# A change to a kernel

A Trainium2 kernel in raw Bass. Each change is traced through the code before it is run; then its result is given, and at the end why.

## The inputs

The reference program's inputs, by name, type and shape:

~~~text
x: float32 [3125, 128]
src: int32 [50000]
dst: int32 [50000]
edge_type_16: int32 [50000]
L0_gnn_eps: float32 [1]
L0_gnn_W1: float32 [128, 128]
L0_gnn_b1: float32 [128]
L0_gnn_W2: float32 [128, 128]
L0_gnn_b2: float32 [128]
L1_gnn_bases: float32 [8, 128, 128]
L1_gnn_coefficients: float32 [16, 8]
L1_gnn_w_self: float32 [128, 128]
~~~

## The kernel

This version passes the check below.

~~~python
import numpy as np
import concourse.bass as bass
from concourse import mybir
from contextlib import ExitStack
F32 = mybir.dt.float32
F16 = mybir.dt.float16
BF16 = mybir.dt.bfloat16
I32 = mybir.dt.int32
ALU = mybir.AluOpType
ACT = mybir.ActivationFunctionType
AX = mybir.AxisListType
N_NODES, N_EDGES, D, N_REL, N_BASES = 3125, 50000, 128, 16, 8
P = 128
TILES = 25
NP = N_NODES // TILES
DIV_MUL, DIV_SHIFT = 5243, 17
BUCKETS = -(-TILES // 2)
WIDE = 2 * NP
EC = 400
EP = N_EDGES // EC
SORTS = [(0, 0, 144, 13, 3), (0, 144, 256, 11, 4), (1, 0, 400, 5, 9)]
COLS = [cols for _, _, cols, _, _ in SORTS]
GROUP = [group for *_, group, _ in SORTS]
GROUPS = [groups for *_, groups in SORTS]
RING = [a * b for a, b in zip(GROUP, GROUPS)]
MOST = [(EP * cols + BUCKETS * (P - 1)) // P for cols in COLS]
ROUNDS = [-(-most // ring) for most, ring in zip(MOST, RING)]
CHUNKS = [rounds * ring for rounds, ring in zip(ROUNDS, RING)]
CHUNKS_BEFORE = [sum(CHUNKS[:s]) for s in range(3)]
COLS_BEFORE = [sum(COLS[:s]) for s in range(3)]
WIDEST = max(CHUNKS)
HOTS = [13, 22, 9]
assert all(ring % hots == 0 for ring, hots in zip(RING, HOTS))
GROW = [-(-group // 4) * 4 for group in GROUP]
BATCH = 8
BATCH_BUFS = 2
BESIDE_ROUNDS = [0, 3, 6]
ALONE_ROUND = [0, 0, 3]
PER_ROUND = [0] + [COLS[s] // (BATCH * BESIDE_ROUNDS[s]) // BATCH_BUFS * BATCH_BUFS for s in (1, 2)]
ALONE = [COLS[s] // BATCH - BESIDE_ROUNDS[s] * PER_ROUND[s] for s in range(3)]
BATCHES_BEFORE = [c // BATCH for c in COLS_BEFORE]
assert all(n % BATCH_BUFS == 0 for n in PER_ROUND) and all(c % BATCH == 0 for c in COLS)
BIG = 1000.0
PARTS_OF = 3
BANK = 512
BT = BANK // D
NBANK = -(-TILES // BT)
SPLIT = 112
EPS = 1e-5
ACT_FIRST = 5
BASES_FIRST = 4
Z_LAG = 4
def build(nc, x, src, dst, etype, eps, W1, b1, W2, b2, bases, coef, w_self, out):
    ctx = ExitStack()
    with ctx:
        def sb(name, shape, dt):
            return ctx.enter_context(nc.sbuf_tensor(name, shape, dt))
        def sem(name):
            return ctx.enter_context(nc.semaphore(name))
        h_table = nc.dram_tensor("h_table", [N_NODES, PARTS_OF * D], BF16).ap()
        z_table = nc.dram_tensor("z_table", [N_NODES * N_REL, D], F32).ap()
        iota_i = sb("iota_i", [P, BANK], I32)
        pidx_i = sb("pidx_i", [P, 4], I32)
        iota_f = sb("iota_f", [P, BANK], F32)
        iota_h = sb("iota_h", [P, BANK], F16)
        iota_run = sb("iota_run", [P, P, BATCH], F16)
        pidx = sb("pidx", [P, 4], F32)
        ident = sb("ident", [P, P], F32)
        before = sb("before", [P, P], F32)
        ones = sb("ones", [P, P], F32)
        zeros_h = sb("zeros_h", [P, P], F16)
        w1_sb = sb("w1_sb", [D, D], F32)
        w2_sb = sb("w2_sb", [D, D], F32)
        ws_sb = sb("ws_sb", [D, D], F32)
        wsT = sb("wsT", [D, D], F32)
        b1_sb = sb("b1_sb", [D, 1], F32)
        b2_sb = sb("b2_sb", [NP, 1, D], F32)
        eps1 = sb("eps1", [P, 1], F32)
        ident_eps = sb("ident_eps", [P, P], F32)
        coef_sb = sb("coef_sb", [P, N_REL * N_BASES], F32)
        bases_sb = sb("bases_sb", [D, N_BASES, D], F32)
        w_rel = sb("w_rel", [D, N_REL, D], F32)
        ends_i = [sb("dst_i", [EP, EC], I32), sb("src_i", [EP, EC], I32)]
        dst_i, src_i = ends_i
        type_i = sb("type_i", [EP, EC], I32)
        t0 = sb("t0", [EP, EC], I32)
        t1 = sb("t1", [EP, EC], I32)
        low_i = sb("low_i", [EP, EC], I32)
        bucket_h = sb("bucket_h", [EP, EC], F16)
        row_i = sb("row_i", [EP, EC], I32)
        scratch = sb("scratch", [P, BUCKETS * EC // 2], F32)
        member_flat = scratch[0:EP, :].bitcast(BF16)
        s0, s1, s2 = (scratch[:, i * WIDEST:(i + 1) * WIDEST].bitcast(I32) for i in range(3))
        pad_f = scratch[:, 3 * WIDEST:4 * WIDEST]
        spare = sb("spare", [P, 8240], F32)
        pos_i = sb("pos_i", [EP, EC], I32)
        chunk_f = [sb(f"chunk_f{l}", [EP, EC], F32) for l in range(2)]
        place_h = [sb(f"place_h{l}", [EP, EC], F16) for l in range(2)]
        code_a = [sb(f"code_a{l}", [EP, EC], F16) for l in range(2)]
        code_b = [sb(f"code_b{l}", [EP, EC], F32) for l in range(2)]
        count = sb("count", [EP, BUCKETS], F32)
        lower = sb("lower", [EP, BUCKETS], F32)
        adjust = sb("adjust", [EP, BUCKETS], F32)
        need_i = sb("need_i", [P, BUCKETS], I32)
        need_f = sb("need_f", [P, BUCKETS], F32)
        upto = sb("upto", [P, BUCKETS], F32)
        le_scr = sb("le_scr", [P, BUCKETS], F32)
        tile_of = sb("tile_of", [P, 4], F32)
        tile_off = [sb(f"tile_off{s}", [1, ROUNDS[s] * GROUPS[s], GROW[s]], I32) for s in range(3)]
        chunk_hot = sb("chunk_hot", [EP, BATCH_BUFS, BATCH, WIDEST], F16)
        place_hot = sb("place_hot", [EP, BATCH_BUFS, P, BATCH], F16)
        place_val_a = sb("place_val_a", [EP, BATCH_BUFS, P, BATCH], F16)
        place_val_b = sb("place_val_b", [EP, BATCH_BUFS, BATCH, P], F16)
        row_of = [sb(f"row_of{s}", [P, CHUNKS[s]], I32) for s in range(3)]
        key_of = [sb(f"key_of{s}", [P, CHUNKS[s]], F32) for s in range(3)]
        row_stage = sb("row_stage", [P, max(GROUPS), max(GROUP)], I32)
        gathered = sb("gathered", [P, RING[1] * PARTS_OF * D // 2], F32)
        gathered_of = [gathered[:, :].bitcast(BF16).rearrange("p (k j d) -> p k j d", j=PARTS_OF, d=D)] * 2 + [
            gathered[:, 0:RING[2] * D].rearrange("p (k d) -> p k d", d=D)]
        node_hot = sb("node_hot", [P, max(HOTS[1] // 2, HOTS[2]) * WIDE], F32)
        node_hot_of = [node_hot[:, :].bitcast(BF16).rearrange("p (k n) -> p k n", n=WIDE)] * 2 + [
            node_hot[:, 0:HOTS[2] * WIDE].rearrange("p (k n) -> p k n", n=WIDE)]
        x_sb = sb("x_sb", [NP, TILES, D], F32)
        h_sb = sb("h_sb", [NP, TILES, D], F32)
        stats = sb("stats", [NP, TILES, 6], F32)
        mv = sb("mv", [NP, TILES, 2], F32)
        sd = sb("sd", [NP, TILES], F32)
        rstd = sb("rstd", [NP, TILES], F32)
        shift = sb("shift", [NP, TILES], F32)
        row_sum = sb("row_sum", [NP, TILES], F32)
        square_sum = sb("square_sum", [NP, TILES], F32)
        neg_mean = sb("neg_mean", [NP, TILES, 1], F32)
        rstd0 = sb("rstd0", [NP, TILES, 1], F32)
        epsc = sb("epsc", [P, 1], F32)
        w_part = gathered[:, 0:N_REL * D].rearrange("p (r d) -> p r d", d=D)
        h_parts = gathered[0:NP, N_REL * D:N_REL * D + TILES * PARTS_OF * D // 2].bitcast(BF16).rearrange(
            "p (t j d) -> p t j d", j=PARTS_OF, d=D)
        featT = gathered[:, N_REL * D:N_REL * D + TILES * NP]
        rest = spare[0:NP, BUCKETS * COLS[0]:BUCKETS * COLS[0] + TILES * D].rearrange("p (t d) -> p t d", d=D)
        w_part_dve = spare[:, BUCKETS * EC:BUCKETS * EC + N_REL * D].rearrange("p (r d) -> p r d", d=D)
        z_stage = spare[0:NP, 0:4 * 1024].rearrange("p (s n) -> p s n", s=4)
        h2T = spare[:, 4096:4096 + TILES * NP]
        hidT = spare[:, 7224:7724]
        y_sum = spare[0:NP, 7724:7724 + BT * D].rearrange("p (t d) -> p t d", d=D)
        ps = ctx.enter_context(nc.psum_tensor("ps", [P, 8, BANK], F32))
        psf = ps[:, :, :].rearrange("p b c -> p (b c)")
        LASTB = NBANK - 1
        USED = NP
        pre_ps = ps[0:EP, 7, 448:448 + BUCKETS]
        tot_ps = ps[:, 7, 480:480 + BUCKETS]
        room = BANK - USED
        sort_regions = []
        for w in CHUNKS:
            parts = [(0, 0, w, ps[:, 7, 0:w]), (1, 0, min(w, room), ps[:, LASTB, USED:USED + min(w, room)])]
            if w > room:
                parts.append((1, room, w, ps[:, 7, w:w + w - room]))
            sort_regions.append(parts)
        ld_edge, ld_eps, ld_type, ld_x, ld_w, ld_c = sem("ld_edge"), sem("ld_eps"), sem("ld_type"), sem("ld_x"), sem("ld_w"), sem("ld_c")
        iota_done = sem("iota_done")
        consts_done = sem("consts_done")
        v = sem("v")
        a = sem("a")
        count_ready = sem("count_ready")
        prefix_done = sem("prefix_done")
        tileof_ready = sem("tileof_ready")
        tilerow_done = sem("tilerow_done")
        toff_ready = sem("toff_ready")
        place_ready = sem("place_ready")
        batch_ready = sem("batch_ready")
        val_ready = sem("val_ready")
        batch_used = sem("batch_used")
        sorted_read = sem("sorted_read")
        decoded = sem("decoded")
        staged = [[sem(f"staged{l}_{g}") for g in range(GROUPS[l])] for l in range(3)]
        begun = sem("begun")
        got = [[sem(f"got{l}_{g}") for g in range(GROUPS[l])] for l in range(3)]
        nhot_ready = sem("nhot_ready")
        nhot_used = sem("nhot_used")
        var_ready = sem("var_ready")
        sd_ready = sem("sd_ready")
        rstd0_ready = sem("rstd0_ready")
        centred = sem("centred")
        keys_decoded = sem("keys_decoded")
        parts_ready = sem("parts_ready")
        rest_ready = sem("rest_ready")
        eps_ready = sem("eps_ready")
        norm_ready = sem("norm_ready")
        h_ready = sem("h_ready")
        h_stored = sem("h_stored")
        rst_ready = sem("rst_ready")
        featT_ps = sem("featT_ps")
        featT_ready = sem("featT_ready")
        hid_ps = sem("hid_ps")
        hid_ready = sem("hid_ready")
        y_ps = sem("y_ps")
        y_used = sem("y_used")
        h2T_ps = sem("h2T_ps")
        h2T_ready = sem("h2T_ready")
        wsT_ps = sem("wsT_ps")
        wsT_ready = sem("wsT_ready")
        wrel_ready = sem("wrel_ready")
        z_ps = sem("z_ps")
        z_even, z_odd = sem("z_even"), sem("z_odd")
        z_stored = [sem(f"z_stored{s}") for s in range(4)]
        out_ready = sem("out_ready")
        out_stored = sem("out_stored")
        x_rows = x.rearrange("(p t) d -> p t d", t=TILES)
        h_rows = h_table.rearrange("(p t) (j d) -> p t j d", t=TILES, d=D)
        z_rows = z_table.rearrange("(p t r) d -> p t (r d)", t=TILES, r=N_REL)
        out_rows = out.rearrange("(p t) d -> p t d", t=TILES)
        PARTS = ((0, SPLIT), (SPLIT, NP))
        groups = [(BT * g, min(TILES, BT * (g + 1))) for g in range(NBANK)]
        def z_half(n):
            return psf[0:NP, (4 + 2 * (n % 2)) * BANK:(6 + 2 * (n % 2)) * BANK]
        def batches_alone(engine, s, sort_batch, first, last):
            turns = (last - first) // BATCH_BUFS
            if turns:
                with engine.Fori(0, turns) as r:
                    for b in range(BATCH_BUFS):
                        sort_batch(s, r * BATCH_BUFS + (first + b), (BATCHES_BEFORE[s] + first + b) % BATCH_BUFS)
            for b in range(first + turns * BATCH_BUFS, last):
                sort_batch(s, b, (BATCHES_BEFORE[s] + b) % BATCH_BUFS)
        def rounds_beside(engine, s, group_work, sort_batch, between=None):
            mid, per_round, alone = ALONE_ROUND[s + 1], PER_ROUND[s + 1], ALONE[s + 1]
            for r0, r1, taken in ((0, mid, 0), (mid, BESIDE_ROUNDS[s + 1], alone)):
                if r0 == r1:
                    continue
                if taken:
                    batches_alone(engine, s + 1, sort_batch, mid * per_round, mid * per_round + alone)
                    if between:
                        between()
                with engine.Fori(r0, r1) as r:
                    for g in range(GROUPS[s]):
                        group_work(s, g, r)
                        for b in range(g * per_round // GROUPS[s], (g + 1) * per_round // GROUPS[s]):
                            sort_batch(s + 1, r * per_round + (taken + b), (BATCHES_BEFORE[s + 1] + taken + b) % BATCH_BUFS)
        def rounds_rest(engine, s, group_work):
            beside = (BESIDE_ROUNDS + [0])[s + 1]
            if beside < ROUNDS[s]:
                with engine.Fori(beside, ROUNDS[s]) as r:
                    for g in range(GROUPS[s]):
                        group_work(s, g, r)
        block = ctx.enter_context(nc.Block())
        def stage_rows(sp, s):
            sp.wait_ge(decoded, s + 1)
            if s:
                for g in range(GROUPS[s]):
                    sp.wait_ge(nhot_used, CHUNKS_BEFORE[s] - RING[s - 1] + min((g + 1) * GROUP[s], RING[s - 1]) + RING[0])
                    sp.dma_start(row_stage[:, g, 0:GROUP[s]],
                                 row_of[s][:, g * GROUP[s]:(g + 1) * GROUP[s]]).then_inc(staged[s][g], 16)
            with nc.sync.Fori(min(s, 1), ROUNDS[s]) as r:
                for g in range(GROUPS[s]):
                    sp.wait_ge(nhot_used, r * RING[s] + (CHUNKS_BEFORE[s] + (g + 1) * GROUP[s] + RING[0] - RING[s]))
                    sp.dma_start(row_stage[:, g, 0:GROUP[s]],
                                 row_of[s][:, bass.ds(r * RING[s] + g * GROUP[s], GROUP[s])]).then_inc(staged[s][g], 16)
        @block.sync
        def _(sp):
            for t, d in ((dst_i, dst), (src_i, src)):
                sp.dma_start(t[:, :], d.rearrange("(p c) -> p c", c=EC)).then_inc(ld_edge, 16)
            for p0, p1 in PARTS:
                sp.dma_start(x_sb[p0:p1, :, :], x_rows[p0:p1, :, :]).then_inc(ld_x, 16)
            sp.dma_start(coef_sb[:, :], coef.rearrange("(o r) b -> o (r b)", o=1).to_broadcast([P, N_REL * N_BASES])).then_inc(ld_c, 16)
            sp.dma_start(bases_sb[:, :, :], bases.rearrange("b i o -> i b o")).then_inc(ld_c, 16)
            sp.dma_start(eps1[:, :], eps.rearrange("(o d) -> o d", o=1).to_broadcast([P, 1])).then_inc(ld_eps, 16)
            sp.dma_start(type_i[:, :], etype.rearrange("(p c) -> p c", c=EC)).then_inc(ld_type, 16)
            sp.dma_start(w1_sb[:, :], W1).then_inc(ld_w, 16)
            sp.dma_start(w2_sb[:, :], W2).then_inc(ld_w, 16)
            sp.dma_start(ws_sb[:, :], w_self).then_inc(ld_w, 16)
            sp.dma_start(b1_sb[:, :], b1.rearrange("(p o) -> p o", o=1)).then_inc(ld_w, 16)
            sp.dma_start(b2_sb[:, 0, :], b2.rearrange("(o d) -> o d", o=1).to_broadcast([NP, D])).then_inc(ld_w, 16)
            sp.wait_ge(parts_ready, PARTS_OF)
            for p0, p1 in PARTS:
                sp.dma_start(h_rows[p0:p1, :, :, :], h_parts[p0:p1, :, :, :]).then_inc(h_stored, 16)
            stage_rows(sp, 0)
            stage_rows(sp, 1)
            for t in range(TILES):
                for half in range(2):
                    slot = (2 * t + half) % 4
                    if half == 0:
                        sp.wait_ge(z_even, t + 1)
                    else:
                        sp.wait_ge(z_odd, t + 1)
                    for p0, p1 in PARTS:
                        sp.dma_start(z_rows[p0:p1, t, half * 1024:(half + 1) * 1024],
                                     z_stage[p0:p1, slot, :]).then_inc(z_stored[slot], 16)
            stage_rows(sp, 2)
            for g in range(NBANK):
                sp.wait_ge(out_ready, g + 1)
                a0, a1 = groups[g]
                for p0, p1 in PARTS:
                    sp.dma_start(out_rows[p0:p1, a0:a1, :], x_sb[p0:p1, a0:a1, :]).then_inc(out_stored, 16)
            sp.wait_ge(out_stored, 32 * NBANK)
        @block.gpsimd
        def _(pool):
            pool.iota(iota_i[:, :], [[1, BANK]], base=0, channel_multiplier=0).then_inc(iota_done, 1)
            pool.iota(pidx_i[:, :], [[P, 4]], base=0, channel_multiplier=1).then_inc(iota_done, 1)
            def add_bases(b0, b1):
                for b in range(b0, b1):
                    base = bases_sb[:, b:b + 1, :].to_broadcast([D, N_REL, D])
                    share = coef_sb[:, :].rearrange("p (r b) -> p r b", b=N_BASES)[:, :, b:b + 1].to_broadcast([D, N_REL, D])
                    pool.tensor_tensor((w_part if b else w_rel)[:, :, :], base, share, ALU.mult).then_inc(wrel_ready, 1)
                    if b:
                        pool.wait_ge(wrel_ready, 2 * b)
                        pool.tensor_tensor(w_rel[:, :, :], w_rel[:, :, :], w_part[:, :, :], ALU.add).then_inc(wrel_ready, 1)
                        pool.wait_ge(wrel_ready, 2 * b + 1)
            pool.wait_ge(ld_c, 32)
            add_bases(0, 3)
            pool.wait_ge(rstd0_ready, 1)
            pool.tensor_tensor(h_sb[:, :, :], x_sb[:, :, :], neg_mean[:, :, :].to_broadcast([NP, TILES, D]),
                               ALU.add).then_inc(centred, 1)
            pool.wait_ge(centred, 1)
            pool.tensor_tensor(h_sb[:, :, :], h_sb[:, :, :], rstd0[:, :, :].to_broadcast([NP, TILES, D]),
                               ALU.mult).then_inc(centred, 1)
            pool.wait_ge(parts_ready, 1)
            pool.tensor_tensor(rest[:, :, :], h_sb[:, :, :], h_parts[:, :, 0, :], ALU.subtract).then_inc(rest_ready, 1)
            pool.wait_ge(rest_ready, 1)
            pool.tensor_copy(h_parts[:, :, 1, :], rest[:, :, :]).then_inc(parts_ready, 1)
            pool.wait_ge(parts_ready, 2)
            pool.tensor_tensor(h_parts[:, :, 2, :], rest[:, :, :], h_parts[:, :, 1, :], ALU.subtract).then_inc(parts_ready, 1)
            add_bases(3, BASES_FIRST)
            for s in range(3):
                table = h_table if s < 2 else z_table
                if s == 2:
                    for q in range(3):
                        pool.wait_ge(z_stored[q], 32 * ((2 * TILES - q + 3) // 4))
                with nc.gpsimd.Fori(0, ROUNDS[s]) as r:
                    for g in range(GROUPS[s]):
                        if s < 2:
                            pool.wait_ge(h_stored, 32)
                        else:
                            pool.wait_ge(z_stored[3], 32 * ((2 * TILES - 3 + 3) // 4))
                        pool.wait_ge(staged[s][g], r * 16 + 16)
                        pool.sem_inc(begun, 1)
                        for i in range(GROUP[s]):
                            place = gathered_of[s][:, g * GROUP[s] + i]
                            pool.indirect_dma_start(
                                place.rearrange("p j d -> p (j d)") if s < 2 else place, None, table,
                                bass.IndirectOffsetOnAxis(ap=row_stage[:, g, i:i + 1], axis=0)).then_inc(got[s][g], 16)
        @block.scalar
        def _(act):
            done = 0
            def own(ins):
                nonlocal done
                ins.then_inc(a, 1)
                done += 1
                act.wait_ge(a, done)
            act.wait_ge(consts_done, 1)
            act.wait_ge(ld_x, 32)
            for t in range(TILES):
                last = nc.scalar.activation(h_sb[:, t, :], x_sb[:, t, :], ACT.Copy, accum_out=row_sum[:, t:t + 1])
            own(last)
            own(nc.scalar.activation(neg_mean[:, :, 0], row_sum[:, :], ACT.Copy, scale=-1.0 / D))
            for t in range(TILES):
                last = nc.scalar.activation(h_sb[:, t, :], x_sb[:, t, :], ACT.Square, bias=neg_mean[:, t, :],
                                            accum_out=square_sum[:, t:t + 1])
            own(last)
            nc.scalar.activation(sd[:, :], square_sum[:, :], ACT.Sqrt, bias=epsc[0:NP, :], scale=1.0 / D).then_inc(sd_ready, 1)
            def sort_batch(s, batch, buf):
                l, c0, *_ = SORTS[s]
                act.wait_ge(place_ready, batch + (BATCHES_BEFORE[s] + 1))
                for i in range(BATCH):
                    nc.scalar.activation(place_val_b[:, buf, i, :], place_hot[:, buf, :, i], ACT.Copy,
                                         scale=code_b[l][:, bass.ds(batch * BATCH + (c0 + i), 1)]).then_inc(val_ready, 1)
            for b in range(ACT_FIRST):
                sort_batch(0, b, b % BATCH_BUFS)
            act.wait_ge(centred, 2)
            nc.scalar.activation(h_sb[:, :, :], h_sb[:, :, :], ACT.Relu).then_inc(h_ready, 1)
            act.wait_ge(h_ready, 1)
            nc.scalar.copy(h_parts[:, :, 0, :], h_sb[:, :, :]).then_inc(parts_ready, 1)
            batches_alone(nc.scalar, 0, sort_batch, ACT_FIRST, ALONE[0])
            for s in (1, 2):
                batches_alone(nc.scalar, s, sort_batch, 0, COLS[s] // BATCH)
            def z_odd_copies(tiles):
                for t in tiles:
                    n = 2 * t + 1
                    act.wait_ge(z_ps, n + 1)
                    if n >= 4:
                        act.wait_ge(z_stored[n % 4], 32 * (n // 4))
                    nc.scalar.copy(z_stage[:, n % 4, :], z_half(n)).then_inc(z_odd, 1)
            for step in range(NBANK + Z_LAG):
                z_tiles = range(*groups[step - Z_LAG]) if step >= Z_LAG else ()
                g = step
                if 0 <= g < NBANK:
                    act.wait_ge(hid_ps, g + 1)
                    w = (groups[g][1] - groups[g][0]) * NP
                    nc.scalar.activation(hidT[:, 0:w], ps[:, 2, 0:w], ACT.Relu, bias=b1_sb[:, :]).then_inc(hid_ready, 1)
                g = step - 3
                if 0 <= g < NBANK:
                    a0, a1 = groups[g]
                    act.wait_ge(h2T_ps, g + 1)
                    nc.scalar.copy(h2T[:, a0 * NP:a1 * NP], ps[:, g % 2, 0:(a1 - a0) * NP]).then_inc(h2T_ready, 1)
                z_odd_copies(z_tiles[:2])
                g = step - 2
                if 0 <= g < NBANK:
                    act.wait_ge(norm_ready, g + 1)
                    for t in range(*groups[g]):
                        last = nc.scalar.activation(h_sb[:, t, :], x_sb[:, t, :], ACT.Relu, bias=shift[:, t:t + 1],
                                                    scale=rstd[:, t:t + 1])
                    last.then_inc(h_ready, 1)
                z_odd_copies(z_tiles[2:])
                g = step - 1
                if 0 <= g < NBANK:
                    a0, a1 = groups[g]
                    act.wait_ge(var_ready, g + 1)
                    nc.scalar.activation(sd[:, a0:a1], mv[:, a0:a1, 1], ACT.Sqrt, bias=epsc[0:NP, :]).then_inc(sd_ready, 1)
        @block.vector
        def _(dve):
            done = 0
            def own(ins):
                nonlocal done
                ins.then_inc(v, 1)
                done += 1
                dve.wait_ge(v, done)
            V = nc.vector
            dve.wait_ge(iota_done, 2)
            V.tensor_copy(iota_f[:, :], iota_i[:, :])
            V.tensor_copy(iota_h[:, :], iota_i[:, :])
            V.memset(ones[:, :], 1.0)
            V.memset(zeros_h[:, :], 0.0)
            V.memset(epsc[:, :], EPS)
            for l in range(2):
                V.memset(place_h[l][:, :], 0.0)
                V.memset(code_a[l][:, :], 0.0)
            V.tensor_copy(iota_run[:, :, :],
                          iota_i[:, 0:P].rearrange("p (v o) -> p v o", o=1).to_broadcast([P, P, BATCH]))
            own(V.tensor_copy(pidx[:, :], pidx_i[:, :]))
            V.tensor_scalar(ident[:, :], iota_f[:, 0:P], pidx[:, 0:1], None, ALU.is_equal)
            V.tensor_scalar(before[:, :], iota_f[:, 0:P], pidx[:, 0:1], None, ALU.is_gt).then_inc(consts_done, 1)
            def mean_var(a0, a1):
                for t in range(a0, a1):
                    last = V.bn_stats(stats[:, t, :], x_sb[:, t, :])
                own(last)
                for t in range(a0, a1):
                    last = V.bn_aggr(mv[:, t, :], stats[:, t, :])
                last.then_inc(var_ready, 1)
            dve.wait_ge(ld_edge, 32)
            def rank_views(s):
                l, c0, cols, *_ = SORTS[s]
                cs = slice(c0, c0 + cols)
                row = (src_i if l == 0 else row_i)[:, cs]
                member_f = member_flat[:, 0:BUCKETS * cols]
                running_f = spare[0:EP, 0:BUCKETS * cols]
                return l, cs, row, low_i[:, cs], t0[:, cs], t1[:, cs], member_f, running_f
            def rank_count(s):
                l, cs, row, low, scr0, scr1, member_f, running_f = rank_views(s)
                cols = COLS[s]
                key = ends_i[l][:, cs]
                member = member_f.rearrange("p (b c) -> p b c", c=cols)
                running = running_f.rearrange("p (b c) -> p b c", c=cols)
                if l == 1:
                    dve.wait_ge(ld_type, 16)
                    own(V.scalar_tensor_tensor(row, dst_i[:, cs], float(N_REL), type_i[:, cs], ALU.mult, ALU.add))
                own(V.tensor_scalar(scr0, key, float(DIV_MUL), None, ALU.mult))
                own(V.tensor_scalar(low, scr0, DIV_SHIFT, None, ALU.logical_shift_right))
                own(V.scalar_tensor_tensor(scr0, low, -float(TILES), key, ALU.mult, ALU.add))
                V.tensor_scalar(scr1, scr0, 1, None, ALU.bitwise_and)
                own(V.tensor_scalar(scr0, scr0, 1, None, ALU.logical_shift_right))
                own(V.scalar_tensor_tensor(low, scr1, float(NP), low, ALU.mult, ALU.add))
                own(V.tensor_copy(bucket_h[:, cs], scr0))
                for b in range(BUCKETS):
                    last = V.tensor_scalar(member[:, b, :], bucket_h[:, cs], float(b), None, ALU.is_equal)
                own(last)
                own(V.tensor_tensor_scan(running_f, member_f, member_f, 0.0, ALU.add, ALU.bypass))
                V.tensor_copy(count[:, 0:1], running[:, 0, cols - 1:cols])
                V.tensor_tensor(count[:, 1:BUCKETS], running[:, 1:BUCKETS, cols - 1], running[:, 0:BUCKETS - 1, cols - 1],
                                ALU.subtract).then_inc(count_ready, 1)
                dve.wait_ge(prefix_done, s + 1)
                dve.wait_ge(count_ready, s + 1)
                V.tensor_copy(lower[:, :], pre_ps)
                own(V.tensor_scalar(need_i[:, :], tot_ps, float(P - 1), None, ALU.add))
                own(V.tensor_scalar(need_i[:, :], need_i[:, :], 7, None, ALU.logical_shift_right))
                own(V.tensor_copy(need_f[:, :], need_i[:, :]))
                own(V.tensor_tensor_scan(upto[:, :], need_f[:, :], need_f[:, :], 0.0, ALU.add, ALU.bypass))
                for q in range(4):
                    own(V.tensor_scalar(le_scr[:, :], upto[:, :], pidx[:, q:q + 1], 0.0, ALU.is_le, ALU.add,
                                        accum_out=tile_of[:, q:q + 1]))
                V.tensor_scalar(tile_of[:, :], tile_of[:, :], float(BUCKETS - 1), float(2 * D), ALU.min, ALU.mult).then_inc(tileof_ready, 1)
                own(V.tensor_tensor(need_f[:, :], upto[:, :], need_f[:, :], ALU.subtract))
                own(V.scalar_tensor_tensor(adjust[:, :], need_f[0:EP, :], float(P), lower[:, :], ALU.mult, ALU.add))
                own(V.scalar_tensor_tensor(adjust[:, :], adjust[:, :], -1.0, count[:, :], ALU.add, ALU.add))
                own(V.tensor_tensor(adjust[:, :], adjust[:, :], running[:, :, cols - 1], ALU.subtract))
                dve.wait_ge(tilerow_done, s + 1)
                V.tensor_copy(tile_off[s][:, :, 0:GROUP[s]],
                              ps[0:1, 7, 0:CHUNKS[s]].rearrange("p (g i) -> p g i", i=GROUP[s])).then_inc(toff_ready, 1)
            def rank_place(s):
                l, cs, row, low, scr0, scr1, member_f, running_f = rank_views(s)
                spot = pos_i[:, cs]
                member = member_f.rearrange("p (b c) -> p b c", c=COLS[s])
                running = running_f.rearrange("p (b c) -> p b c", c=COLS[s])
                for b in range(BUCKETS):
                    last = V.scalar_tensor_tensor(running[:, b, :], running[:, b, :], adjust[:, b:b + 1], member[:, b, :],
                                                  ALU.add, ALU.mult)
                own(last)
                own(V.tensor_reduce(chunk_f[l][:, cs], running.rearrange("p b c -> p c b"), AX.X, ALU.add))
                own(V.tensor_copy(spot, chunk_f[l][:, cs]))
                V.tensor_scalar(scr0, spot, 7, None, ALU.logical_shift_right)
                own(V.tensor_scalar(scr1, spot, P - 1, None, ALU.bitwise_and))
                V.tensor_copy(chunk_f[l][:, cs], scr0)
                own(V.tensor_copy(place_h[l][:, cs], scr1))
                V.tensor_scalar(scr0, row, 8, 4, ALU.logical_shift_right, ALU.logical_shift_left)
                own(V.tensor_scalar(scr1, low, 4, None, ALU.logical_shift_right))
                own(V.scalar_tensor_tensor(scr0, scr0, 1.0, scr1, ALU.add, ALU.add))
                own(V.tensor_scalar(scr1, scr0, 2048.0, -4096.0, ALU.is_gt, ALU.mult))
                own(V.tensor_tensor(code_a[l][:, cs], scr0, scr1, ALU.add))
                V.tensor_scalar(scr0, row, 255, 4, ALU.bitwise_and, ALU.logical_shift_left)
                own(V.tensor_scalar(scr1, low, 15, None, ALU.bitwise_and))
                own(V.scalar_tensor_tensor(code_b[l][:, cs], scr0, -2048.0, scr1, ALU.add, ALU.add))
            def sort_batch(s, batch, buf):
                l, c0, *_ = SORTS[s]
                dve.wait_ge(batch_used, batch + (BATCHES_BEFORE[s] + 1))
                run = bass.ds(batch * BATCH + c0, BATCH)
                V.tensor_tensor(place_hot[:, buf, :, :], iota_run[0:EP, :, :],
                                place_h[l][:, run].rearrange("p (o c) -> p o c", o=1).to_broadcast([EP, P, BATCH]),
                                ALU.is_equal).then_inc(place_ready, 1)
                for i in range(BATCH):
                    V.tensor_scalar(chunk_hot[:, buf, i, 0:CHUNKS[s]], iota_h[0:EP, 0:CHUNKS[s]],
                                    chunk_f[l][:, bass.ds(batch * BATCH + (c0 + i), 1)], None, ALU.is_equal)
                dve.wait_ge(place_ready, batch + (BATCHES_BEFORE[s] + 1))
                V.tensor_tensor(place_val_a[:, buf, :, :], place_hot[:, buf, :, :],
                                code_a[l][:, run].rearrange("p (o c) -> p o c", o=1).to_broadcast([EP, P, BATCH]),
                                ALU.mult).then_inc(batch_ready, 1)
            def read_sorted(s):
                dve.wait_ge(batch_used, BATCH_BUFS + BATCHES_BEFORE[s] + COLS[s] // BATCH)
                if s:
                    dve.wait_ge(nhot_used, RING[0] + CHUNKS_BEFORE[s - 1] + BESIDE_ROUNDS[s] * RING[s - 1])
                w = CHUNKS[s]
                pa = ps[:, 7, 0:w]
                V.tensor_scalar(s0[:, 0:w], pa, -1.0, None, ALU.add)
                V.tensor_scalar(s2[:, 0:w], pa, 0.0, 4096.0, ALU.is_lt, ALU.mult)
                last = V.tensor_scalar(pad_f[:, 0:w], pa, 0.0, BIG, ALU.is_equal, ALU.mult)
                for k, c0, c1, where in sort_regions[s]:
                    if k == 1:
                        last = V.tensor_scalar(s1[:, c0:c1], where, 2048.0, None, ALU.add)
                last.then_inc(sorted_read, 1)
                dve.wait_ge(sorted_read, s + 1)
                if s < 2:
                    V.memset(ps[:, LASTB, USED:BANK], 0.0)
            def decode_rows(s):
                w = CHUNKS[s]
                own(V.tensor_tensor(s0[:, 0:w], s0[:, 0:w], s2[:, 0:w], ALU.add))
                own(V.tensor_scalar(s0[:, 0:w], s0[:, 0:w], 0.0, None, ALU.max))
                own(V.tensor_scalar(s2[:, 0:w], s0[:, 0:w], 4, 8, ALU.logical_shift_right, ALU.logical_shift_left))
                own(V.tensor_scalar(row_of[s][:, :], s1[:, 0:w], 4, None, ALU.logical_shift_right))
                V.tensor_tensor(row_of[s][:, :], row_of[s][:, :], s2[:, 0:w], ALU.add).then_inc(decoded, 1)
                dve.wait_ge(decoded, s + 1)
            def decode_keys(s):
                w = CHUNKS[s]
                own(V.tensor_scalar(s0[:, 0:w], s0[:, 0:w], 15, 4, ALU.bitwise_and, ALU.logical_shift_left))
                own(V.tensor_scalar(s1[:, 0:w], s1[:, 0:w], 15, None, ALU.bitwise_and))
                own(V.tensor_tensor(pad_f[:, 0:w], pad_f[:, 0:w], s0[:, 0:w], ALU.add))
                V.tensor_tensor(key_of[s][:, :], pad_f[:, 0:w], s1[:, 0:w], ALU.add).then_inc(keys_decoded, 1)
                dve.wait_ge(keys_decoded, s + 1)
            def node_hots(s, g, r):
                for i in range(GROUP[s]):
                    k = g * GROUP[s] + i
                    dve.wait_ge(nhot_used, r * RING[s] + (CHUNKS_BEFORE[s] + k + 1 + RING[0] - HOTS[s]))
                    V.tensor_scalar(node_hot_of[s][:, k % HOTS[s], :], (iota_h if s < 2 else iota_f)[:, 0:WIDE], key_of[s][:, bass.ds(r * RING[s] + k, 1)],
                                    None, ALU.is_equal).then_inc(nhot_ready, 1)
            def add_bases():
                dve.wait_ge(wrel_ready, 2 * BASES_FIRST - 1)
                for b in range(BASES_FIRST, N_BASES):
                    base = bases_sb[:, b:b + 1, :].to_broadcast([D, N_REL, D])
                    share = coef_sb[:, :].rearrange("p (r b) -> p r b", b=N_BASES)[:, :, b:b + 1].to_broadcast([D, N_REL, D])
                    own(V.tensor_tensor(w_part_dve[:, :, :], base, share, ALU.mult))
                    V.tensor_tensor(w_rel[:, :, :], w_rel[:, :, :], w_part_dve[:, :, :], ALU.add).then_inc(wrel_ready, 2)
                    dve.wait_ge(wrel_ready, 2 * b + 1)
            rank_count(0)
            rank_place(0)
            for b in range(BATCH_BUFS):
                sort_batch(0, b, b)
            dve.wait_ge(sd_ready, 1)
            V.reciprocal(rstd0[:, :, 0], sd[:, :]).then_inc(rstd0_ready, 1)
            batches_alone(nc.vector, 0, sort_batch, BATCH_BUFS, ALONE[0])
            read_sorted(0)
            decode_rows(0)
            decode_keys(0)
            dve.wait_ge(ld_eps, 16)
            own(V.tensor_scalar(eps1[:, :], eps1[:, :], 1.0, None, ALU.add))
            V.tensor_scalar(ident_eps[:, :], ident[:, :], eps1[:, :], None, ALU.mult).then_inc(eps_ready, 1)
            dve.wait_ge(parts_ready, PARTS_OF)
            rank_count(1)
            for s in (1, 2):
                rank_place(s)
                if s > 1:
                    dve.wait_ge(nhot_used, RING[0] + CHUNKS_BEFORE[s - 1])
                rounds_beside(nc.vector, s - 1, node_hots, sort_batch, add_bases if s == 2 else None)
                if s < 2:
                    read_sorted(s)
                    decode_rows(s)
                    decode_keys(s)
                    rounds_rest(nc.vector, s - 1, node_hots)
                    rank_count(s + 1)
            dve.wait_ge(nhot_used, RING[0] + CHUNKS_BEFORE[2])
            for g, (a0, a1) in enumerate(groups):
                n = min(WIDE, (a1 - a0) * NP)
                if g == LASTB:
                    dve.wait_ge(batch_used, BATCH_BUFS + BATCHES_BEFORE[2] + COLS[2] // BATCH)
                V.tensor_copy(featT[:, a0 * NP:a1 * NP].rearrange("p (b n) -> p b n", n=n),
                              ps[:, g, 0:(a1 - a0) * D].rearrange("p (b c) -> p b c", c=min(2, a1 - a0) * D)[:, :, 0:n]
                              ).then_inc(rst_ready, 1)
            read_sorted(2)
            def z_even_copies(tiles):
                for t in tiles:
                    n = 2 * t
                    dve.wait_ge(z_ps, n + 1)
                    if n >= 4:
                        dve.wait_ge(z_stored[n % 4], 32 * (n // 4))
                    V.tensor_copy(z_stage[:, n % 4, :], z_half(n)).then_inc(z_even, 1)
            for step in range(NBANK + Z_LAG):
                z_tiles = range(*groups[step - Z_LAG]) if step >= Z_LAG else ()
                z_even_copies(z_tiles[:2])
                if step == NBANK + 2:
                    decode_rows(2)
                if step == NBANK + 3:
                    decode_keys(2)
                g = step - 2
                if 0 <= g < NBANK:
                    a0, a1 = groups[g]
                    dve.wait_ge(sd_ready, g + 2)
                    own(V.reciprocal(rstd[:, a0:a1], sd[:, a0:a1]))
                    V.scalar_tensor_tensor(shift[:, a0:a1], mv[:, a0:a1, 0], -1.0, rstd[:, a0:a1],
                                           ALU.mult, ALU.mult).then_inc(norm_ready, 1)
                g = step - 1
                if 0 <= g < NBANK:
                    a0, a1 = groups[g]
                    y = y_sum[:, 0:a1 - a0, :]
                    dve.wait_ge(y_ps, g + 1)
                    V.tensor_tensor(y, ps[0:NP, 3, 0:(a1 - a0) * D].rearrange("p (t d) -> p t d", d=D),
                                    b2_sb[:, :, :].to_broadcast([NP, a1 - a0, D]), ALU.add).then_inc(y_used, 1)
                    dve.wait_ge(y_used, g + 1)
                    own(V.scalar_tensor_tensor(x_sb[:, a0:a1, :], y, 0.0, x_sb[:, a0:a1, :], ALU.max, ALU.add))
                    mean_var(a0, a1)
                z_even_copies(z_tiles[2:])
            dve.wait_ge(wsT_ps, 1)
            V.tensor_copy(wsT[:, :], ps[:, 7, 0:D]).then_inc(wsT_ready, 1)
            rounds_rest(nc.vector, 2, node_hots)
            dve.wait_ge(nhot_used, RING[0] + sum(CHUNKS))
            for g, (a0, a1) in enumerate(groups):
                V.tensor_tensor(x_sb[:, a0:a1, :], x_sb[:, a0:a1, :],
                                psf[0:NP, a0 * D:a1 * D].rearrange("p (t d) -> p t d", d=D), ALU.add).then_inc(out_ready, 1)
        @block.tensor
        def _(pe):
            T = nc.tensor
            pe.sem_inc(nhot_used, RING[0])
            pe.sem_inc(batch_used, BATCH_BUFS)
            pe.wait_ge(consts_done, 1)
            def zero_bank(b):
                return T.matmul(ps[:, b, :], zeros_h[:, :], iota_h[:, :], start=True, stop=False, skip_group_check=True)
            def rank_sums(l):
                pe.wait_ge(count_ready, l + 1)
                T.matmul(pre_ps, before[0:EP, 0:EP], count[:, :], start=True, stop=True)
                T.matmul(tot_ps, ones[0:EP, :], count[:, :], start=True, stop=True).then_inc(prefix_done, 1)
                pe.wait_ge(tileof_ready, l + 1)
                for q in range(-(-CHUNKS[l] // P)):
                    w = min(P, CHUNKS[l] - q * P)
                    last = T.matmul(ps[0:1, 7, q * P:q * P + w], tile_of[:, q:q + 1], ident[:, 0:w], start=True, stop=True)
                last.then_inc(tilerow_done, 1)
                pe.wait_ge(toff_ready, l + 1)
            def sort_batch(s, batch, buf):
                pe.wait_ge(batch_ready, batch + (BATCHES_BEFORE[s] + 1))
                for i in range(BATCH):
                    n = batch * BATCH + (COLS_BEFORE[s] + i + 1)
                    for k, c0, c1, where in sort_regions[s]:
                        if k:
                            pe.wait_ge(val_ready, n)
                        val = place_val_b[:, buf, i, :] if k else place_val_a[:, buf, :, i]
                        last = T.matmul(where, val, chunk_hot[:, buf, i, c0:c1], start=False, stop=False,
                                        skip_group_check=True)
                last.then_inc(batch_used, 1)
            def add_up(s, g, r):
                _, offs = nc.values_load_multi_w_load_instructions(
                    tile_off[s][0:1, bass.ds(r * GROUPS[s] + g, 1), 0:GROUP[s]].rearrange("p g i -> p (g i)"),
                    engines=[mybir.EngineType.PE], min_val=0, max_val=(BUCKETS - 1) * 2 * D,
                    skip_runtime_bounds_check_because="the row is cut to the last bucket")
                pe.wait_ge(got[s][g], r * (16 * GROUP[s]) + 16 * GROUP[s])
                for i in range(GROUP[s]):
                    k = g * GROUP[s] + i
                    pe.wait_ge(nhot_ready, r * RING[s] + (CHUNKS_BEFORE[s] + k + 1))
                    for half in range(2 if s == 2 else 0):
                        last = T.matmul(psf[0:NP, bass.ds(offs[i] + half * D, D)],
                                        node_hot_of[s][:, k % HOTS[s], half * NP:(half + 1) * NP], gathered_of[s][:, k, :],
                                        start=False, stop=False, skip_group_check=True)
                    for part in range(PARTS_OF if s < 2 else 0):
                        last = T.matmul(psf[:, bass.ds(offs[i], WIDE)], gathered_of[s][:, k, part, :],
                                        node_hot_of[s][:, k % HOTS[s], :], start=False, stop=False, skip_group_check=True)
                    last.then_inc(nhot_used, 1)
            rank_sums(0)
            for b in range(8):
                zero_bank(b)
            batches_alone(nc.tensor, 0, sort_batch, 0, ALONE[0])
            pe.wait_ge(decoded, 1)
            pe.wait_ge(h_ready, 1)
            pe.wait_ge(eps_ready, 1)
            for t in range(TILES):
                c = t // 2 * 2 * D + t % 2 * NP
                T.matmul(psf[:, c:c + NP], h_sb[:, t, :], ident_eps[0:NP, 0:NP], start=False, stop=False, skip_group_check=True)
            rank_sums(1)
            zero_bank(7)
            for s in (1, 2):
                rounds_beside(nc.tensor, s - 1, add_up, sort_batch)
                if s < 2:
                    pe.wait_ge(decoded, s + 1)
                    rounds_rest(nc.tensor, s - 1, add_up)
                    rank_sums(s + 1)
                    zero_bank(7)
            for step in range(NBANK + Z_LAG):
                g = step - 1
                if 0 <= g < NBANK:
                    a0, a1 = groups[g]
                    pe.wait_ge(hid_ready, g + 1)
                    pe.wait_ge(rst_ready, 4)
                    if g:
                        pe.wait_ge(y_used, g)
                    for t in range(a0, a1):
                        c = (t - a0) * D
                        last = T.matmul(ps[0:NP, 3, c:c + D], hidT[:, (t - a0) * NP:(t - a0 + 1) * NP], w2_sb[:, :],
                                        start=True, stop=True)
                    last.then_inc(y_ps, 1)
                g = step
                if 0 <= g < NBANK:
                    w = (groups[g][1] - groups[g][0]) * NP
                    pe.wait_ge(rst_ready, max(g + 1, 3))
                    pe.wait_ge(ld_w, 80)
                    if g:
                        pe.wait_ge(hid_ready, g)
                    T.matmul(ps[:, 2, 0:w], w1_sb[:, :], featT[:, groups[g][0] * NP:groups[g][1] * NP], start=True, stop=True).then_inc(hid_ps, 1)
                g = step - 3
                if 0 <= g < NBANK:
                    a0, a1 = groups[g]
                    pe.wait_ge(h_ready, g + 2)
                    if g >= 2:
                        pe.wait_ge(h2T_ready, g - 1)
                    for t in range(a0, a1):
                        last = T.transpose(ps[:, g % 2, (t - a0) * NP:(t - a0 + 1) * NP], h_sb[:, t, :], ident[0:NP, 0:NP])
                    last.then_inc(h2T_ps, 1)
                g = step - Z_LAG
                if 0 <= g < NBANK:
                    pe.wait_ge(h2T_ready, g + 1)
                    pe.wait_ge(rst_ready, NBANK)
                    pe.wait_ge(sorted_read, 3)
                    pe.wait_ge(wrel_ready, 2 * N_BASES - 1)
                    for t in range(*groups[g]):
                        for half in range(2):
                            if t:
                                pe.wait_ge(z_odd if half else z_even, t)
                            for q in range(2):
                                last = T.matmul(z_half(half)[:, q * BANK:(q + 1) * BANK], h2T[:, t * NP:(t + 1) * NP],
                                                w_rel[:, half * 8 + q * 4:half * 8 + q * 4 + 4, :], start=True, stop=True)
                            last.then_inc(z_ps, 1)
            pe.wait_ge(z_even, TILES)
            pe.wait_ge(z_odd, TILES)
            pe.wait_ge(ld_w, 80)
            T.transpose(ps[:, 7, 0:D], ws_sb[:, :], ident[:, :]).then_inc(wsT_ps, 1)
            pe.wait_ge(wsT_ready, 1)
            pe.wait_ge(y_used, NBANK)
            for b in range(NBANK):
                zero_bank(b)
            for t in range(TILES):
                T.matmul(psf[0:NP, t * D:(t + 1) * D], h2T[:, t * NP:(t + 1) * NP], wsT[:, :], start=False, stop=False,
                         skip_group_check=True)
            rounds_rest(nc.tensor, 2, add_up)
_INS = ["x", "src", "dst", "edge_type_16", "L0_gnn_eps", "L0_gnn_W1", "L0_gnn_b1", "L0_gnn_W2", "L0_gnn_b2",
        "L1_gnn_bases", "L1_gnn_coefficients", "L1_gnn_w_self"]
def kernel(**inputs):
    import concourse.bacc as _bacc
    from concourse.bass_utils import run_bass_kernel_spmd as _run
    nc = _bacc.Bacc("TRN2", target_bir_lowering=False, num_devices=1)
    arrays, args = {}, []
    for name in _INS:
        a = np.ascontiguousarray(inputs[name])
        arrays[f"in_{name}"] = a
        args.append(nc.dram_tensor(f"in_{name}", a.shape, mybir.dt.from_np(a.dtype), kind="ExternalInput").ap())
    out = nc.dram_tensor("out", (N_NODES, D), F32, kind="ExternalOutput").ap()
    build(nc, *args, out)
    r = _run(nc, [arrays], core_ids=[0])
    return r.results[0]["out"]
~~~

## The check

Each version is built for the chip and then run in the instruction-level simulator with its race detector on. The run must end, and the outputs must be finite and agree with the reference within bounds. A version can fail by a data race, a semaphore race, a deadlock, NaN or inf, wrong values, a read of memory that it has not written, or a refusal by the build. The simulator fills memory that was never written with NaN and refuses most reads of bytes that still belong to an earlier tile.

## Change 1, to the kernel above

~~~diff
--- before.py
+++ after.py
@@ -18,7 +18,7 @@
 WIDE = 2 * NP
 EC = 400
 EP = N_EDGES // EC
-SORTS = [(0, 0, 144, 13, 3), (0, 144, 256, 11, 4), (1, 0, 400, 5, 9)]
+SORTS = [(0, 0, 144, 13, 3), (0, 144, 256, 4, 11), (1, 0, 400, 5, 9)]
 COLS = [cols for _, _, cols, _, _ in SORTS]
 GROUP = [group for *_, group, _ in SORTS]
 GROUPS = [groups for *_, groups in SORTS]
@@ -188,8 +188,6 @@
         h_ready = sem("h_ready")
         h_stored = sem("h_stored")
         rst_ready = sem("rst_ready")
-        featT_ps = sem("featT_ps")
-        featT_ready = sem("featT_ready")
         hid_ps = sem("hid_ps")
         hid_ready = sem("hid_ready")
         y_ps = sem("y_ps")
@@ -232,7 +230,8 @@
                 with engine.Fori(r0, r1) as r:
                     for g in range(GROUPS[s]):
                         group_work(s, g, r)
-                        for b in range(g * per_round // GROUPS[s], (g + 1) * per_round // GROUPS[s]):
+                        b0, b1 = (min(n, GROUPS[s] - 1) * per_round // (GROUPS[s] - 1) for n in (g, g + 1))
+                        for b in range(b0, b1):
                             sort_batch(s + 1, r * per_round + (taken + b), (BATCHES_BEFORE[s + 1] + taken + b) % BATCH_BUFS)
         def rounds_rest(engine, s, group_work):
             beside = (BESIDE_ROUNDS + [0])[s + 1]
~~~

### Trace

1. The diff, in order.
 - `SORTS[1]` goes from (11, 4) to (4, 11): GROUP = [13, 4, 5], GROUPS = [3, 11, 9]. It reaches RING, GROW, `tile_off[1]`, `row_stage`, `staged[1]`, `got[1]`, and the loops of `stage_rows`, gpsimd, `add_up` and `node_hots`.
 - The semaphores `featT_ps` and `featT_ready` go.
 - `rounds_beside` spreads the batches over the first GROUPS[s]-1 groups. It touches DVE and PE order, and so `batch_used` and `nhot_used`.

2. Derived constants. RING[1] = 4·11 = 44 as before. CHUNKS = [156, 264, 405], ROUNDS = [4, 6, 9], and 44 % 22 = 0, so the assert holds. GROW[1] = 4, so `tile_off[1]` is [1, 66, 4], 1056 bytes against 1152. `row_stage` is [P, 11, 13], 572 bytes against 468. The net growth is 8 bytes. The copy into `tile_off[1]` views 264 columns as 66×4, which matches.

3. Semaphores. Nothing printed uses the two removed names. `staged` and `got` hold 3+11+9 = 23 each, and the sum of all named semaphores is 100. The Trainium skill's overview gives 256 per core, so there is room.

4. Is every batch still sorted exactly once? For s=0, per_round is 10 and the divisor 2: g=0 takes 0..4, g=1 takes 5..9, g=2 takes min(2,2)·5 = 10 to 10, none. For s=1, per_round is 8 and the divisor 10: the starts are 0,0,1,2,3,4,4,5,6,7,8 and the end is 8. All are covered, with buffers still alternating by parity.

5. Can the new order deadlock DVE against PE? Both call the same `rounds_beside`, so groups and batches come in the same order on each. `sort_batch` on DVE waits for the batch two back, which PE reaches after groups whose one-hots DVE has already issued. ACT runs its batches alone, paced by `place_ready`. No cycle appears.

6. Gather slots at the change from sort 0 to sort 1. `stage_rows(sp, 1)` waits for 156−39+min((g+1)·4, 39)+39. Subtracting the initial 39, g=0 needs 121 chunks used, g=1 needs 125, g=2 needs 129. Slots up to 4(g+1) of round 3 are then free, so `gathered` itself is protected.

7. The same wait also guards `row_stage[:, g, 0:GROUP[s]]`. Does it cover the old readers of that row? Sort 0, round 3, group 1 stages columns 0:13 of `row_stage[:, 1]`, and gpsimd reads them one by one in `indirect_dma_start` for chunks 130..142. The completion is `got[0][1]`, which PE awaits at 3·208+208 = 832 before consuming chunk 130. The new write of `row_stage[:, 1, 0:4]` needs only 125 chunks used, all in round 3 group 0 (117..129). That proves `got[0][0]`, not `got[0][1]`.

8. Group 2 likewise: its old readers are chunks 143..155, while the new write to `row_stage[:, 2, 0:4]` waits for 129. With the old size 11, the thresholds were 117+22 = 139 and 117+33 = 150, inside groups 1 and 2, each implying a full `got` wait on PE. Group 0 at 121 is still inside chunks 117..129, so that row is covered.

9. Does something else order these accesses? `stage_rows(sp, 1)` begins with `decoded` ≥ 2. That follows `read_sorted(1)`, which waits for 39+0+3·39, that is 117 chunks used, the end of round 2. Round 3 is left to `rounds_rest`. Gpsimd does `sem_inc(begun, 1)` but no engine waits on `begun`. SP never waits on `staged`. The Trainium skill's DMA page says DMAs through one engine or queue are not ordered without a completion semaphore, so SP's own queue gives no cover. The earlier staging write of the same row, issued after 104 chunks were used, is also unordered with the new one.

10. The change from sort 1 to sort 2: g needs 156+220+min(5(g+1), 44) chunks used. Old group g begins 4g into that round, and 5(g+1) > 4g for g=0..8 (44 > 32 at the end). Those rows are covered.

11. Forecast. Sizes, batch coverage and gather slots close. `row_stage` rows 1 and 2 are rewritten for sort 1 with no wait that follows sort 0's last gathers reading them. In time those gathers would often be finished, so values may well stay right, but the missing edge exists on every schedule and an ordering-based detector should report it. A data race is the expected first failure.

Verdict before the run: it fails with a data race (chance of passing: 10 in 100).

### Result

The version failed with a data race.

~~~text
RaceCondition: Single-core race (core 0)
WRITE(row_stage) without proper synchronization with prior op READ(row_stage) that updates got0_1 to 640, but this WRITE only waited on got0_1 >= 624. The current op is SDMA packets on HWDGE queue of SP (qSPDynamicHW) engines 0,1,2,3,4,5,6,7,8,9,10,11,12,13,14,15 (#28 on engine 0).
Prior Instruction I-614 :  PL DMACopy out=[dt.bfloat16@gathered_set+4992:[[16896, 128], [1, 384]]] in=[dt.bfloat16@h_table_set:[[384, 3125], [1, 384]], dt.int32@row_stage_set+13:[[143, 128], [1, 1]], R[Pool_last_index_612]] queue=qPoolDynamic mode=Copy oob_is_err=True cce_op=AluOpType.bypass single_packet=False ant_dge_precooked=False  update:S[got0_1]+=16
Current Instruction I-106 :  SP DMACopy wait:S[nhot_used]>=164 out=[dt.int32@row_stage_set+13:[[143, 128], [1, 4]]] in=[dt.int32@row_of1_set+4:[[264, 128], [1, 4]]] queue=qSPDynamicHW mode=Copy oob_is_err=True cce_op=AluOpType.bypass single_packet=False ant_dge_precooked=False  update:S[staged1_1]+=16
~~~

## Trying a fix

Step 7 found this fault. I-106 rewrites `row_stage[:, 1, 0:4]` at `nhot_used` 164, that is 125 chunks plus 39. The gather I-614 brings `got0_1` to 640, while only round 2's 624 is proved. Step 8's row 2 has the same slip.

~~~diff
--- before.py
+++ after.py
@@ -245,5 +245,6 @@
             if s:
                 for g in range(GROUPS[s]):
-                    sp.wait_ge(nhot_used, CHUNKS_BEFORE[s] - RING[s - 1] + min((g + 1) * GROUP[s], RING[s - 1]) + RING[0])
+                    freed = max(min((g + 1) * GROUP[s], RING[s - 1]), min(g, GROUPS[s - 1] - 1) * GROUP[s - 1] + 1)
+                    sp.wait_ge(nhot_used, CHUNKS_BEFORE[s] - RING[s - 1] + freed + RING[0])
                     sp.dma_start(row_stage[:, g, 0:GROUP[s]],
                                  row_of[s][:, g * GROUP[s]:(g + 1) * GROUP[s]]).then_inc(staged[s][g], 16)
~~~

Rows 1 and 2 now wait for 131 and 144 used chunks, semaphore values 170 and 183. Each count includes the first chunk of the old group, which PE consumes only after that group's full `got`. Gather-slot thresholds never fall, and sort 2's stay unchanged. PE finishes sort 0 without sort 1's rows, so no wait cycle arises. No storage is added. A second fault hidden behind this race is the remaining risk. Chance of passing: 90 in 100.

The patched version passed the check.

The patched version passed in the simulator, not on a chip. The patch cures the fault: row 1's store follows a full `got[0][1]`, and row 2's a full `got[0][2]`. No run tested the two rows apart. The `min(g, GROUPS[s - 1] - 1)` term also raises rows 3 to 5, which sort 0 never read, but that holds nothing back, because SP has passed that count at row 2. An added wait for the final count of `got[s-1][g]`, for the rows with `g < GROUPS[s - 1]`, beside the old `nhot_used` wait, would also serve; it was not run.

## Why change 1 failed

A staging row that one engine's DMAs read and another engine's DMA rewrites may be rewritten only after a wait that follows the completion of its last reader. The rule comes from the message, and the Trainium skill's DMA page agrees: the completion semaphore orders DMAs, the queue does not.

Before the change, groups of 11 gave 139 and 150 chunks, inside the old groups 1 and 2. On a chip nothing orders the pair either, so the last sort-0 gathers could take sort 1's row numbers; this is not run.

The trace in hindsight. Steps 7 and 8 decided it, and the message's pair is exactly that of step 7. Step 9 closed the other possible orderings.

The result settles the row 1 doubt. The message names neither row 2 nor the unordered earlier staging write of step 9, but the code leaves both gaps open. The patched version closes both: its counts imply the old group's gathers, and each gather waited for its staging write. The deadlock and batch-coverage doubts closed in steps 4 and 5 fit the pass.

To carry over. When group sizes change and two phases reuse one staging buffer, recompute each reuse threshold per row and check that it falls in or after the group whose reads must be finished. A threshold that protects the gather slots need not protect the index rows.
